# A change to a kernel

A Trainium2 kernel in raw Bass. Each change is traced through the code before it is run; then its result is given, and at the end why.

## The inputs

From the reference program:

~~~python
kernel_name = 'mk_seq_postln_d1_jaxref_r8_0adee2'
~~~

The reference program's inputs, by name, type and shape:

~~~text
L0_attn_x: float32 [4, 1024, 128]
L0_attn_Wq: float32 [128, 128]
L0_attn_Wk: float32 [128, 128]
L0_attn_Wv: float32 [128, 128]
L0_attn_Wo: float32 [128, 128]
L0_attn_Wg1: float32 [128, 8]
L0_attn_Wg2: float32 [8, 128]
L0_attn_ln_w: float32 [128]
L0_attn_ln_b: float32 [128]
L0_ffn_gate_w: float32 [128, 8]
L0_ffn_Wg: float32 [8, 128, 352]
L0_ffn_Wu: float32 [8, 128, 352]
L0_ffn_Wd: float32 [8, 352, 128]
L0_ffn_Sg: float32 [128, 176]
L0_ffn_Su: float32 [128, 176]
L0_ffn_Sd: float32 [176, 128]
~~~

## The kernel

This version passes the check below. Parts that the changes do not touch are left out, as marked.

~~~python
import math
from contextlib import ExitStack
import numpy as np
import concourse.bass as bass
from concourse import mybir
TOKENS, CH, HEADS, HD = 4096, 128, 16, 8
P = 128
H = P // 2
TILES = TOKENS // P
SEQ = 1024
BATCH_TILES = SEQ // P
EPS = 1e-5
U = 4
EXPERTS, TOP, INNER, SHARED = 8, 2, 352, 176
IC = 3
SC = 2
SLOTS = 2 * P
REGION = TOKENS + SLOTS
SLOT_TILES = (TOP * TOKENS + EXPERTS * (SLOTS - 1)) // SLOTS
DUMMY = SLOT_TILES - TOP * TOKENS // SLOTS
ROW = 132
DEST, WEIGHT = 128, 129
R = 4
QUADS = TILES // R
XR, KR, TR, VR, GR = 4, 4, 3, 5, 3
LAST_STEP = TILES + 5
SHARED_FROM = TILES + 1
SPLIT_FROM = 10
FINALS, FT = 8, TILES // 8
DEVIATION_CUTS = (0, 2, 4, 6, 7, 8)
DEVIATION_LAG = 1
FINALS_ON_ACT = 6
YROWS = TOP * TOKENS + (EXPERTS + DUMMY) * SLOTS
FAR_BELOW = -3.0e38
def head_of_turned(f):
    p, r, j = f // H, f % H // 32, f % 32 // HD
    return 2 * (4 * r + j) + p
def constants():
    f = np.float32
    d = HD
    inv = (f(1.0) / np.power(f(10000.0), np.arange(0, d, 2, dtype=f) / f(d))).astype(f)
    ang = (np.arange(SEQ, dtype=f)[:, None] * inv[None, :]).astype(f).astype(np.float64)
    cos = np.concatenate([np.cos(ang), np.cos(ang)], -1)
    sin = np.concatenate([-np.sin(ang), np.sin(ang)], -1)
    tab = lambda a: np.tile(a.reshape(BATCH_TILES, P, d).transpose(1, 0, 2), (1, TOKENS // SEQ, 1)).reshape(P, TILES * d)
    row = np.arange(P)
    tri = (row[:, None] % H) <= np.arange(H)[None, :]
    own = head_of_turned(row)[:, None] == (row[None, :] // HD)
    center = 0.5 * (np.eye(P) - 1.0 / P)
    parts = {"cos": tab(cos), "sin": tab(sin), "tri": tri, "own": own, "center": center, "identity": np.eye(P),
             "spread": (row[:, None] % 32) // HD == np.arange(4)[None, :],
             "countdown": np.tile(EXPERTS - np.arange(EXPERTS)[None, :], (P, 1)),
             "first": np.tile(np.arange(EXPERTS)[None, :] * REGION, (P, 1)),
             "row": np.arange(P)[:, None],
             "small": np.tile(np.array([[CH * EPS, EPS, -0.5]]), (P, 1))}
    at, n = {}, 0
    for k, a in parts.items():
        at[k] = (n, a.shape[1]); n += a.shape[1]
    return np.concatenate([np.asarray(a, f) for a in parts.values()], 1), at
def index_constants():
    p = np.arange(P)[:, None, None]
    pairs = (np.arange(TOP)[None, None, :] * TOKENS + np.arange(TILES)[None, :, None] * P + p).reshape(P, -1)
    return pairs.astype(np.int32)
def pad_rows():
    rows = np.zeros(((EXPERTS + DUMMY) * SLOTS, ROW), np.int32)
    rows[:, DEST] = TOP * TOKENS + np.arange(len(rows))
    return rows.view(np.float32)
def half_constants():
    r = np.arange(P)
    return np.concatenate([np.eye(P), r[:, None] < r[None, :], np.ones((P, P))], 1).astype(np.float16)
_, CONST_AT = constants()
CONST_W = sum(w for _, w in CONST_AT.values())
def build(nc, x, xT, Wqkv, Wg1T, Wg2, Wo, ln, gate_w, Wg, Wu, Wd, Sgu, Sd, consts, halves, indices, pads, out):
    f32, f16, i32, u32 = mybir.dt.float32, mybir.dt.float16, mybir.dt.int32, mybir.dt.uint32
    ALU, ACT, AX = mybir.AluOpType, mybir.ActivationFunctionType, mybir.AxisListType
    ctx = ExitStack()
    with ctx:
        sb = lambda n, s, d=f32: ctx.enter_context(nc.sbuf_tensor(n, s, d))
        ps = lambda n, s, d=f32: ctx.enter_context(nc.psum_tensor(n, s, d))
        sem = lambda n: ctx.enter_context(nc.semaphore(n))
        const_sb = sb("const_sb", [P, CONST_W])
        C = lambda k: const_sb[:, CONST_AT[k][0]:CONST_AT[k][0] + CONST_AT[k][1]]
        half = sb("half", [P, 3 * P], f16)
        earlier_tokens, all_ones = half[:, P:2 * P], half[:, 2 * P:]
        destinations = sb("destinations", [P, TOP * TILES], i32)
        w_raw = sb("w_raw", [P, 3 * P])
        w_qkv = sb("w_qkv", [P, 3 * P])
        w_gate = sb("w_gate", [P, P])
        g1T = sb("g1T", [HD, P])
        g2 = sb("g2", [HD, P])
# ... lines 91 to 106 left out
        roped = sb("roped", [P, KR, 2 * P])
        turned_qk = sb("turned_qk", [P, 2, 2 * P])
        turns = sb("turns", [P, TR, 6 * P])
        v_rows = sb("v_rows", [P, KR, P])
        v_spread = sb("v_spread", [P, VR, 2, 8, 32])
        masked_energies = sb("masked_energies", [P, 2, 2, 512])
        states = sb("states", [P, 2, 2 * P])
        gate_tanh = sb("gate_tanh", [P, GR, P])
        gated_out = sb("gated_out", [P, 2, P])
        squares_out = sb("squares_out", [P, P])
# ... lines 117 to 145 left out
        FFN_LOADS = 16 * (3 + 2 + IC)
# ... lines 147 to 164 left out
        scaled_y = arena[:, n:n + U * 2 * P].rearrange("p (a b n) -> p a b n", a=U, b=2)
        slots_T = sb("slots_T", [P, 2, 2, SLOTS], f16)
        slot_meta = sb("slot_meta", [P, U, 2, 2])
        shared_hidden_T = masked_energies[:, :, :, :]
        shared_silu_T = v_spread[:, 0:4, :, :, :].rearrange("p a c i n -> p (a c i n)").rearrange("p (a c n) -> p a c n", a=2, c=SC)
        x1_flat = x1_rows[:, :, :, :].rearrange("p t c n -> p (t c n)")
        y0 = x1_flat[:, 0:TILES * P].rearrange("p (t c) -> p t c", c=P)
# ... lines 172 to 177 left out
        rows = nc.dram_tensor("rows", [(EXPERTS + 1) * REGION, ROW], f32).ap()
        ydram = nc.dram_tensor("ydram", [YROWS, P], f32).ap()
        b_in = ps("b_in", [P, 512])
        b_turn = ps("b_turn", [P, 1024])
        b_es = ps("b_es", [P, 2, 512])
        b_so = ps("b_so", [P, 1024])
        b_p = ps("b_p", [P, 512])
        state_before, first_half_kv = b_so[:, 384:512], b_so[:, 512:640]
        outT = b_so[:, 640:768]
        gate_ps = b_turn[:, 2 * P:3 * P]
        projected_out = b_p[:, 0:2 * P]
        x1T_ps = b_p[:, 2 * P:3 * P]
        logits_ps = b_p[:, 3 * P:3 * P + R * EXPERTS]
        rank_ps = b_p[:, 3 * P + R * EXPERTS:3 * P + (2 * R + 1) * EXPERTS]
        shared_up_banks = [b_es[:, 0, :], b_es[:, 1, :], b_turn[:, 0:512], b_turn[:, 512:]]
        shared_y = [b_in[:, :], b_so[:, 0:512]]
        slots_T_ps = b_in[:, 0:SLOTS]
        y_ps = b_p[:, 0:SLOTS]
        up_banks = [(b_es[:, 0, :], b_es[:, 1, :], b_so[:, 0:512]), (b_turn[:, 0:512], b_turn[:, 512:], b_so[:, 512:])]
        weights_loaded = sem("weights_loaded")
        x_loaded = sem("x_loaded")
        indices_loaded = sem("indices_loaded")
# ... lines 200 to 203 left out
        setup_dve = sem("setup_dve")
        setup_pool = sem("setup_pool")
# ... lines 206 to 210 left out
        v_done = sem("v_done")
# ... lines 212 to 214 left out
        turned = sem("turned")
        turns_copied = sem("turns_copied")
        gate_tanh_done = sem("gate_tanh_done")
        states_done = sem("states_done")
        states_masked = sem("states_masked")
        attended = sem("attended")
        gated = sem("gated")
        bank_p_written = sem("bank_p_written")
# ... lines 223 to 240 left out
        base_set = sem("base_set")
# ... lines 242 to 274 left out
        energies_done = sem("energies_done")
        masked = [sem(f"masked{r}") for r in range(2)]
# ... lines 277 to 282 left out
        def tile(t):
            return 0 <= t < TILES
        def quad_routed(s):
            t = s - 5
            return t // R if tile(t) and t % R == R - 1 else None
# ... lines 288 to 296 left out
        def exists(t, n=SLOT_TILES):
            return not isinstance(t, int) or 0 <= t < n
        def stage(i, j, lag):
            k = j + lag
            return exists(U * i + k), U * i + k, k % U, i + k // U
# ... lines 302 to 366 left out
        @block.tensor
        def _(pe):
            pe.wait_ge(weights_loaded, 128)
            pe.wait_ge(setup_dve, 6)
            def proj(t):
                if not tile(t):
                    return
                pe.wait_ge(xT_loaded[t % XR], 16 * (t // XR + 1))
                if tile(t - 1):
                    pe.wait_ge(v_done, t)
                x_t = xT_ring[:, t % XR, :]
                nc.tensor.matmul(b_in[:, 0:3 * P], x_t, w_qkv[:, :], start=True, stop=True)
                for c in range(2):
                    for p in range(2):
                        w_half = bass.AP(w_raw, offset=2 * P + p * HD, ap=[[3 * P, P], [2 * HD, HEADS // 2], [1, HD]])
                        mm = nc.tensor.matmul(b_in[H * p:H * p + H, 3 * P + H * c:3 * P + H * c + H], x_t[:, H * c:H * c + H], w_half,
                                              start=True, stop=True, tile_position=(0, H * p))
                mm.then_inc(projected, 1)
            def turn(t):
                if not tile(t):
                    return
                pe.wait_ge(roped_done, t + 1)
                if tile(t - 1):
                    pe.wait_ge(turns_copied, t); pe.wait_ge(gate_tanh_done, t)
                nc.tensor.matmul(gate_ps, w_gate[:, :], xT_ring[:, t % XR, :], start=True, stop=True)
                nc.tensor.transpose(b_turn[:, 0:P], roped[:, t % KR, P:2 * P], C("identity"))
                nc.tensor.transpose(b_turn[:, P:2 * P], roped[:, t % KR, 0:P], C("identity")).then_inc(turned, 1)
            def energies(t):
                if not tile(t):
                    return
                pe.wait_ge(turns_copied, t + 1)
                if tile(t - 1):
                    pe.wait_ge(masked[0], t); pe.wait_ge(masked[1], t)
                for c in range(2):
                    for g in range(4):
                        p, r = g // 2, g % 2
                        own_rows = slice(32 * g, 32 * g + 32)
                        keys = turns[own_rows, t % TR, 4 * P + H * c:4 * P + H * c + H]
                        queries = turns[own_rows, t % TR, 0:4 * P].rearrange("f (j n) -> f j n", j=4)[:, :, H * c:H * c + H]
                        mm = nc.tensor.matmul(b_es[H * p:H * p + H, r, 256 * c:256 * c + 256], keys, queries, start=True, stop=True,
                                              tile_position=(32 * g, H * p))
                mm.then_inc(energies_done, 1)
            def state(t):
                if not tile(t):
                    return
                pe.wait_ge(v_done, t + 1)
                if tile(t - 1):
                    pe.wait_ge(states_masked, t)
                if tile(t - 2):
                    pe.wait_ge(gated, t - 1)
                if t % BATCH_TILES:
                    k = (t - 1) % KR
                    nc.tensor.matmul(state_before, roped[:, k, P:2 * P], v_rows[:, k, :], start=(t % BATCH_TILES == 1), stop=True, skip_group_check=True)
                nc.tensor.matmul(first_half_kv, roped[0:H, t % KR, P:2 * P], v_rows[0:H, t % KR, :], start=True, stop=True).then_inc(states_done, 1)
            def attend(t):
                if not tile(t):
                    return
                pe.wait_ge(states_masked, t + 2 if tile(t + 1) else TILES)
                pe.wait_ge(masked[0], t + 1); pe.wait_ge(masked[1], t + 1)
                first = t % BATCH_TILES == 0
                qT = turns[:, t % TR, 5 * P:6 * P]
                if not first:
                    nc.tensor.matmul(outT, states[:, t % 2, 0:P], qT, start=True, stop=False, skip_group_check=True)
                nc.tensor.matmul(outT[:, H:P], states[:, t % 2, P:2 * P], qT[:, H:P], start=first, stop=False, skip_group_check=True)
                for b in range(2):
                    for c in range(2):
                        for a in range(4):
                            i = 2 * a + b
                            scores = masked_energies[:, t % 2, i // 4, 256 * c + H * (i % 4):256 * c + H * (i % 4) + H]
                            mm = nc.tensor.matmul(outT[32 * a:32 * a + 32, H * c:H * c + H], v_spread[:, t % VR, c, i, :], scores,
                                                  start=False, stop=(b == 1), tile_position=(0, 32 * a), skip_group_check=True)
                mm.then_inc(attended, 1)
            def bank_p(s):
                routed = quad_routed(s - 1)
                if not (tile(s - 2) or tile(s - 5) or routed is not None):
                    return
                if tile(s - 3):
                    pe.wait_ge(x_summed, s - 2)
                if tile(s - 5):
                    pe.wait_ge(x1T_hi_done, s - 4); pe.wait_ge(x1T_lo_done, s - 4)
                if routed is not None:
                    pe.wait_ge(logits_copied, routed + 1)
                if quad_routed(s - 2) is not None:
                    pe.wait_ge(rank_read, quad_routed(s - 2) + 1)
                last = None
                if s == 5:
                    pe.wait_ge(setup_dve, 9)
                if tile(s - 5):
                    t = s - 5
                    o = logits_ps[:, (t % R) * EXPERTS:(t % R + 1) * EXPERTS]
                    xh, xl = x1T[:, 0, t * P:(t + 1) * P], x1T[:, 1, t * P:(t + 1) * P]
                    nc.tensor.matmul(o, xh, router_w_hi[:, :], start=True, stop=False)
                    nc.tensor.matmul(o, xl, router_w_hi[:, :], start=False, stop=False)
                    last = nc.tensor.matmul(o, xh, router_w_lo[:, :], start=False, stop=True)
                if routed is not None:
                    pe.wait_ge(choice_marked, routed + 1)
                    marks = chosen[:, routed % 2, :, :].rearrange("p t e -> p (t e)")
                    nc.tensor.matmul(rank_ps, earlier_tokens, marks, start=True, stop=True)
                    for d in range(1, R + 1):
                        last = nc.tensor.matmul(rank_ps[:, d * EXPERTS:], all_ones, marks[:, 0:(R + 1 - d) * EXPERTS], start=False, stop=True, skip_group_check=True)
                if tile(s - 4):
                    pe.wait_ge(x1_done, s - 3)
                    last = nc.tensor.transpose(x1T_ps, x1_rows[:, s - 4, 0, 0:P], C("identity"))
                if tile(s - 2):
                    pe.wait_ge(gated, s - 1)
                    last = nc.tensor.matmul(projected_out, gated_out[:, s % 2, :], rhs2[:, :], start=True, stop=True)
                last.then_inc(bank_p_written, 1)
# ... lines 474 to 484 left out
            def shared_down(q):
                k = q % 2
                pe.wait_ge(shared_hidden_done, 2 * q + 2)
                if q >= 2:
                    pe.wait_ge(shared_added, q - 1)
                for n in range(4):
                    o = shared_y[k][:, n * P:(n + 1) * P]
                    nc.tensor.matmul(o, shared_hidden_T[:, k, 0, n * P:(n + 1) * P], shared_w_down[:, 0, :], start=True, stop=False)
                    mm = nc.tensor.matmul(o, shared_hidden_T[0:SHARED - P, k, 1, n * P:(n + 1) * P], shared_w_down[0:SHARED - P, 1, :], start=False, stop=True)
                mm.then_inc(shared_y_done, 1)
            def shared(q):
                if q == 0:
                    pe.wait_ge(weights_hi_done, 1); pe.wait_ge(weights_lo_done, 1)
                    pe.wait_ge(weights_padded, 4); pe.wait_ge(ffn_loaded, FFN_LOADS)
                    pe.wait_ge(masked[0], TILES); pe.wait_ge(masked[1], TILES)
                    pe.wait_ge(gate_tanh_done, TILES); pe.wait_ge(turns_copied, TILES)
                    pe.wait_ge(v_done, TILES)
                if q < QUADS:
                    pe.wait_ge(x1T_lo_done, R * q + R); pe.wait_ge(x1T_hi_done, R * q + R)
                    shared_up(q)
                if q:
                    shared_down(q - 1)
            proj(0)
            nc.tensor.matmul(b_p[:, 0:P], C("center"), wo_scaled[:, :], start=True, stop=True)
            nc.tensor.matmul(b_p[:, P:2 * P], g1T[:, :], g2[:, :], start=True, stop=True)
            nc.tensor.matmul(b_p[:, 2 * P:3 * P], ln_b_cols[:, :], wo[:, :], start=True, stop=True).then_inc(setup_products, 1)
            proj(1)
            pe.wait_ge(setup_act, 4)
            turn(0)
            proj(2)
            for s in range(LAST_STEP + 1):
                energies(s)
                state(s)
                bank_p(s)
                proj(s + 3)
                turn(s + 1)
# ... lines 521 to 539 left out
            def expert_of(t):
                return pe.value_load(tile_list[0:1, bass.ds(2 * t + 1, 1)], min_val=0, max_val=EXPERTS - 1)
# ... lines 542 to 578 left out
        def _(act):
# ... lines 580 to 585 left out
            act.wait_ge(weights_loaded, 128)
            nc.scalar.activation(rhs2[:, 0:P], C("center"), ACT.Copy).then_inc(setup_act, 1)
            def silu_qk(t):
                act.wait_ge(projected, t + 1)
                if tile(t - KR):
                    act.wait_ge(cos_done, t - KR + 1); act.wait_ge(sin_done, t - KR + 1)
                nc.scalar.activation(qk[:, t % KR, :], b_in[:, 0:2 * P], ACT.Silu).then_inc(qk_silu_done, 1)
            def v_copy(t):
                if tile(t - KR):
                    act.wait_ge(states_done, t - KR + 2)
                nc.scalar.activation(v_rows[:, t % KR, :], b_in[:, 2 * P:3 * P], ACT.Copy)
                if tile(t - VR):
                    act.wait_ge(attended, t - VR + 1)
                for p in range(2):
                    spread = bass.AP(v_spread, offset=p * H * VR * 512 + (t % VR) * 512 + p * HD,
                                     ap=[[VR * 512, H], [64, 8], [48, 2], [1, HD]])
                    ins = nc.scalar.activation(spread, b_in[H * p:H * p + H, 3 * P:4 * P].rearrange("q (a b d) -> q a b d", b=2, d=HD), ACT.Copy)
                ins.then_inc(v_done, 1)
            def turns_copy(t):
                if not tile(t):
                    return
                act.wait_ge(turned, t + 1)
                if tile(t - TR):
                    act.wait_ge(attended, t - TR + 1)
                for j in range(4):
                    nc.scalar.activation(turns[:, t % TR, j * P:(j + 1) * P], b_turn[:, P:2 * P], ACT.Copy, scale=C("spread")[:, j:j + 1])
                nc.scalar.activation(turns[:, t % TR, 4 * P:6 * P], b_turn[:, 0:2 * P], ACT.Copy).then_inc(turns_copied, 1)
                if tile(t - GR):
                    act.wait_ge(gated, t - GR + 1)
                nc.scalar.activation(gate_tanh[:, t % GR, :], gate_ps, ACT.Tanh, scale=0.5).then_inc(gate_tanh_done, 1)
            def x1T_hi(t):
                if not tile(t):
# ... lines 618 to 641 left out
            def split(e):
                if e < 0:
                    act.wait_ge(ffn_loaded, FFN_LOADS)
                    nc.scalar.activation(shared_hi[:, :, 0:SHARED], shared_staged[:, :, :], ACT.Copy).then_inc(weights_hi_done, 1)
                else:
                    nc.scalar.activation(w_hi[:, e, :, 0:INNER], ffn_staged[:, e, :, :], ACT.Copy).then_inc(weights_hi_done, 1)
            def shared(q):
                for c in range(SC):
# ... lines 650 to 652 left out
                    elif q == 0 and c == 0:
                        act.wait_ge(attended, TILES)
                    nc.scalar.activation(shared_silu_T[:, q % 2, c, :], shared_up_banks[c], ACT.Silu).then_inc(shared_silu_done, 1)
            act.wait_ge(setup_pool, 3)
            silu_qk(0); v_copy(0)
            act.wait_ge(setup_products, 1)
            nc.scalar.activation(w_gate[:, :], b_p[:, P:2 * P], ACT.Copy).then_inc(setup_act, 1)
            nc.scalar.activation(rhs2[:, P:], b_p[:, 0:P], ACT.Copy, scale=math.sqrt(CH)).then_inc(setup_act, 1)
            nc.scalar.activation(bias_row[:, :], b_p[:, 2 * P:3 * P], ACT.Copy).then_inc(setup_act, 1)
            silu_qk(1); v_copy(1)
            turns_copy(0)
# ... lines 664 to 721 left out
        @block.vector
        def _(dve):
            dve.wait_ge(weights_loaded, 128)
            for a in range(2):
                nc.vector.tensor_copy(w_qkv[:, a * P:(a + 1) * P].rearrange("c (p i d) -> c p i d", p=2, d=HD),
                                      w_raw[:, a * P:(a + 1) * P].rearrange("c (i p d) -> c p i d", p=2, d=HD)).then_inc(setup_dve, 1)
            nc.vector.tensor_copy(w_qkv[:, 2 * P:], w_raw[:, 2 * P:]).then_inc(setup_dve, 1)
            nc.vector.tensor_scalar(wo_scaled[:, :], wo[:, :], ln_w_b[:, 0:1], None, ALU.mult).then_inc(setup_dve, 1)
            nc.vector.memset(ones[:, :], 1.0).then_inc(setup_dve, 1)
            dve.wait_ge(setup_dve, 5)
            nc.vector.tensor_scalar(ln_b_cols[:, :], ones[:, :], ln_w_b[:, 1:2], None, ALU.mult).then_inc(setup_dve, 1)
            def rope_cos(t):
                if not tile(t):
                    return
                dve.wait_ge(qk_silu_done, t + 1)
                if tile(t - KR):
                    dve.wait_ge(turned, t - KR + 1)
                    dve.wait_ge(states_done, t - KR + 2)
                cos = const_sb[:, CONST_AT["cos"][0] + t * HD:CONST_AT["cos"][0] + (t + 1) * HD].unsqueeze(1).broadcast_to([P, 2 * HEADS, HD])
                nc.vector.tensor_tensor(roped[:, t % KR, :].rearrange("p (h d) -> p h d", d=HD),
                                        qk[:, t % KR, :].rearrange("p (h d) -> p h d", d=HD), cos, ALU.mult).then_inc(cos_done, 1)
            def rope_add(t):
                if not tile(t):
                    return
                dve.wait_ge(cos_done, t + 1); dve.wait_ge(sin_done, t + 1)
                nc.vector.tensor_tensor(roped[:, t % KR, :], roped[:, t % KR, :], turned_qk[:, t % 2, :], ALU.add).then_inc(roped_done, 1)
            def mask(t, r):
                if not tile(t):
                    return
                dve.wait_ge(energies_done, t + 1)
                if tile(t - 2):
                    dve.wait_ge(attended, t - 1)
                tri = C("tri").unsqueeze(1).broadcast_to([P, 8, H])
                nc.vector.tensor_tensor(masked_energies[:, t % 2, r, :].rearrange("p (b n) -> p b n", n=H),
                                        b_es[:, r, :].rearrange("p (b n) -> p b n", n=H), tri, ALU.mult).then_inc(masked[r], 1)
            def mask_states(t):
                if not tile(t):
                    return
                dve.wait_ge(states_done, t + 1)
                if tile(t - 2):
                    dve.wait_ge(attended, t - 1)
                if t % BATCH_TILES:
                    nc.vector.tensor_tensor(states[:, t % 2, :].rearrange("p (a n) -> p a n", a=2), b_so[:, 384:640].rearrange("p (a n) -> p a n", a=2),
                                            C("own").unsqueeze(1).broadcast_to([P, 2, P]), ALU.mult).then_inc(states_masked, 1)
                else:
                    nc.vector.tensor_tensor(states[:, t % 2, P:2 * P], first_half_kv, C("own"), ALU.mult).then_inc(states_masked, 1)
            def gate(t):
                if not tile(t):
                    return
                dve.wait_ge(attended, t + 1); dve.wait_ge(gate_tanh_done, t + 1)
                if tile(t - 2):
                    dve.wait_ge(bank_p_written, t - 1)
                nc.vector.scalar_tensor_tensor(out=gated_out[:, t % 2, :], in0=gate_tanh[:, t % GR, :], scalar=1.0, in1=outT,
                                               op0=ALU.add, op1=ALU.mult).then_inc(gated, 1)
            def add_x(t):
                if not tile(t):
                    return
                if t % R == 0:
                    dve.wait_ge(x_biased, t // R + 1)
                dve.wait_ge(powers_done, t + 1)
                if tile(t - 2):
                    dve.wait_ge(x1_done, t - 1)
                nc.vector.scalar_tensor_tensor(out=x_plus[:, t % 2, :], in0=projected_out[:, P:2 * P], scalar=rstd[:, t % 2, 0:1], in1=x_sb[:, t, :],
                                               op0=ALU.mult, op1=ALU.add).then_inc(x_summed, 1)
            def x1_shifted(t):
                if not tile(t):
                    return
                dve.wait_ge(powers_done, t + 2); dve.wait_ge(x1_moments, t + 1)
                nc.vector.scalar_tensor_tensor(out=x1_shift[:, t % 2:t % 2 + 1], in0=stat[:, 1 - t % 2, 1:2], scalar=-1.0, in1=rstd[:, 1 - t % 2, 1:2],
                                               op0=ALU.mult, op1=ALU.mult).then_inc(x1_shift_done, 1)
            def x_stats(t):
                if not tile(t):
                    return
                dve.wait_ge(x_summed, t + 1)
                nc.vector.bn_stats(moment_parts[:, t % 2, :], x_plus[:, t % 2, :]).then_inc(x1_stats, 1)
# ... lines 797 to 865 left out
                chain(nc.vector.tensor_tensor(pair_counts[:, :], base[:, :], C("first"), ALU.subtract))
# ... lines 867 to 874 left out
                chain(nc.vector.tensor_scalar(ended[:, :], tile_sums[3][:, :], C("row"), None, ALU.is_le))
# ... lines 876 to 878 left out
                chain(nc.vector.tensor_tensor(entry[:, 2:3], C("row"), entry[:, 1:2], ALU.subtract))
# ... lines 880 to 886 left out
            rope_cos(2)
            nc.vector.tensor_copy(base[:, :], C("first")).then_inc(base_set, 1)
            nc.vector.tensor_copy(router_w_hi[:, :], router_w[:, :]).then_inc(setup_dve, 1)
            dve.wait_ge(setup_dve, 7); dve.wait_ge(base_set, 1)
            nc.vector.tensor_tensor(router_w_lo[:, :], router_w[:, :], router_w_hi[:, :], ALU.subtract).then_inc(setup_dve, 1)
            nc.vector.memset(chosen[:, :, R, :], 0.0).then_inc(setup_dve, 1)
            nc.vector.memset(w_hi_rows[:, :, INNER:], 0.0).then_inc(weights_padded, 1)
            nc.vector.memset(w_lo_rows[:, :, INNER:], 0.0).then_inc(weights_padded, 1)
            nc.vector.memset(shared_hi[:, :, SHARED:], 0.0).then_inc(weights_padded, 1)
            nc.vector.memset(shared_lo[:, :, SHARED:], 0.0).then_inc(weights_padded, 1)
            dve.wait_ge(indices_loaded, 16); dve.wait_ge(setup_pool, 3)
            nc.vector.tensor_copy(x1_rows[:, :, :, DEST:DEST + 1].bitcast(i32), destinations[:, :].rearrange("p (t c) -> p t c", c=TOP).unsqueeze(3)).then_inc(destinations_set, 1)
            for s in range(LAST_STEP + 1):
                mask_states(s)
                rope_add(s + 2)
                for r in range(2):
                    mask(s, r)
                add_x(s - 2)
                x1_shifted(s - 3)
                x_stats(s - 2)
                if quad_routed(s - 1) is not None:
# ... lines 908 to 973 left out
        def _(pool):
            nc.gpsimd.memset(silu_warm[:, :], 0.0).then_inc(warm_zeroed, 1)
            nc.gpsimd.memset(v_spread[:, :, :, :, :], 0.0).then_inc(setup_pool, 1)
            nc.gpsimd.memset(stat[:, :, :], 1.0).then_inc(setup_pool, 1)
            nc.gpsimd.memset(x1_rows[:, :, :, P:], 0.0).then_inc(setup_pool, 1)
            pool.wait_ge(weights_loaded, 128)
            def rope_sin(t):
                if not tile(t):
                    return
                pool.wait_ge(qk_silu_done, t + 1)
                if tile(t - 2):
                    pool.wait_ge(roped_done, t - 1)
                sin = const_sb[:, CONST_AT["sin"][0] + t * HD:CONST_AT["sin"][0] + (t + 1) * HD].rearrange("p (s d) -> p s d", s=2)
                sin = sin.unsqueeze(1).broadcast_to([P, 2 * HEADS, 2, HD // 2])
                swapped = bass.AP(qk, offset=(t % KR) * 2 * P + HD // 2, ap=[[KR * 2 * P, P], [HD, 2 * HEADS], [-(HD // 2), 2], [1, HD // 2]])
                nc.gpsimd.tensor_tensor(turned_qk[:, t % 2, :].rearrange("p (h s d) -> p h s d", s=2, d=HD // 2), swapped, sin, ALU.mult).then_inc(sin_done, 1)
            def powers(s):
                if not (tile(s - 2) or tile(s - 3)):
                    return
                if tile(s - 2):
                    pool.wait_ge(squares_summed, s - 1)
                if tile(s - 3):
                    pool.wait_ge(x1_moments, s - 2)
                if tile(s - 5):
                    pool.wait_ge(x1_done, s - 4)
                small = C("small")
                nc.gpsimd.tensor_tensor(var_eps[:, :], bass.AP(stat, offset=3 * (s % 2), ap=[[6, P], [2, 2]]), small[:, 0:2], ALU.add).then_inc(var_eps_done, 1)
                pool.wait_ge(var_eps_done, s - 1)
                nc.gpsimd.tensor_tensor(rstd[:, s % 2, :], var_eps[:, :], small[:, 2:3].broadcast_to([P, 2]), ALU.pow).then_inc(powers_done, 1)
            def scatter(t, c):
                if t % R == 0 and c == 0:
                    pool.wait_ge(placed, t // R + 1); pool.wait_ge(weighed, t // R + 1); pool.wait_ge(destinations_set, 1)
                nc.gpsimd.indirect_dma_start(out=rows, out_offset=bass.IndirectOffsetOnAxis(ap=place[:, t // R, c, t % R:t % R + 1], axis=0),
                                             in_=x1_rows[:, t, c, :], in_offset=None).then_inc(rows_scattered[t % R], 16)
            def bias(g):
                if g == 0:
                    pool.wait_ge(x_loaded, 64); pool.wait_ge(setup_act, 4)
                xq = x_sb[:, R * g:R * g + R, :]
                nc.gpsimd.tensor_tensor(xq, xq, bias_row[:, :].unsqueeze(1).broadcast_to([P, R, P]), ALU.add).then_inc(x_biased, 1)
            def split(e):
                pool.wait_ge(weights_hi_done, e + 2)
                if e < 0:
                    nc.gpsimd.tensor_tensor(shared_lo[:, :, 0:SHARED], shared_staged[:, :, :], shared_hi[:, :, 0:SHARED], ALU.subtract).then_inc(weights_lo_done, 1)
                else:
                    nc.gpsimd.tensor_tensor(w_lo[:, e, :, 0:INNER], ffn_staged[:, e, :, :], w_hi[:, e, :, 0:INNER], ALU.subtract).then_inc(weights_lo_done, 1)
            for t in range(3):
                rope_sin(t)
            ready = []
            for s in range(LAST_STEP + 1):
# ... lines 1023 to 1025 left out
                powers(s)
                if first is not None:
                    scatter(first, 1)
                rope_sin(s + 3)
                if s % R == 0 and tile(s):
                    bias(s // R)
                if s > SPLIT_FROM and (s - SPLIT_FROM) % 2 == 1 and (s - SPLIT_FROM) // 2 <= EXPERTS:
# ... lines 1033 to 1037 left out
            def scatter_results(j, n):
                pool.wait_ge(table_made, 1); pool.wait_ge(yscaled[j], n)
                for b in range(2):
                    nc.gpsimd.indirect_dma_start(out=ydram, out_offset=bass.IndirectOffsetOnAxis(ap=slot_meta[:, j, b, 0:1].bitcast(u32), axis=0),
# ... lines 1042 to 1064 left out
def kernel(**inputs):
# ... lines 1066 to 1079 left out
    for name, array in data.items():
        array = _np.ascontiguousarray(array)
        arrays["in_" + name] = array
        args[name] = nc.dram_tensor("in_" + name, array.shape, _mybir.dt.from_np(array.dtype), kind="ExternalInput").ap()
    out = nc.dram_tensor("out_0", (TOKENS, CH), _mybir.dt.float32, kind="ExternalOutput").ap()
# ... lines 1085 to 1088 left out
~~~

## The check

Each version is built for the chip and then run in the instruction-level simulator with its race detector on. The run must end, and the outputs must be finite and agree with the reference within bounds. A version can fail by a data race, a semaphore race, a deadlock, NaN or inf, wrong values, a read of memory that it has not written, or a refusal by the build. The simulator fills memory that was never written with NaN and refuses most reads of bytes that still belong to an earlier tile.

## Change 1, to the kernel above

~~~diff
--- before.py
+++ after.py
@@ -22,7 +22,7 @@
 DEST, WEIGHT = 128, 129
 R = 4
 QUADS = TILES // R
-XR, KR, TR, VR, GR = 4, 4, 3, 5, 3
+XR, KR, TR, VR, GR, SR = 4, 4, 3, 5, 3, 3
 LAST_STEP = TILES + 5
 SHARED_FROM = TILES + 1
 SPLIT_FROM = 10
@@ -32,9 +32,6 @@
 FINALS_ON_ACT = 6
 YROWS = TOP * TOKENS + (EXPERTS + DUMMY) * SLOTS
 FAR_BELOW = -3.0e38
-def head_of_turned(f):
-    p, r, j = f // H, f % H // 32, f % 32 // HD
-    return 2 * (4 * r + j) + p
 def constants():
     f = np.float32
     d = HD
@@ -45,7 +42,7 @@
     tab = lambda a: np.tile(a.reshape(BATCH_TILES, P, d).transpose(1, 0, 2), (1, TOKENS // SEQ, 1)).reshape(P, TILES * d)
     row = np.arange(P)
     tri = (row[:, None] % H) <= np.arange(H)[None, :]
-    own = head_of_turned(row)[:, None] == (row[None, :] // HD)
+    own = (row[:, None] // HD) == (row[None, :] // HD)
     center = 0.5 * (np.eye(P) - 1.0 / P)
     parts = {"cos": tab(cos), "sin": tab(sin), "tri": tri, "own": own, "center": center, "identity": np.eye(P),
              "spread": (row[:, None] % 32) // HD == np.arange(4)[None, :],
@@ -84,7 +81,6 @@
         earlier_tokens, all_ones = half[:, P:2 * P], half[:, 2 * P:]
         destinations = sb("destinations", [P, TOP * TILES], i32)
         w_raw = sb("w_raw", [P, 3 * P])
-        w_qkv = sb("w_qkv", [P, 3 * P])
         w_gate = sb("w_gate", [P, P])
         g1T = sb("g1T", [HD, P])
         g2 = sb("g2", [HD, P])
@@ -107,10 +103,11 @@
         roped = sb("roped", [P, KR, 2 * P])
         turned_qk = sb("turned_qk", [P, 2, 2 * P])
         turns = sb("turns", [P, TR, 6 * P])
-        v_rows = sb("v_rows", [P, KR, P])
+        v_rows = sb("v_rows", [P, KR, 2, P])
         v_spread = sb("v_spread", [P, VR, 2, 8, 32])
-        masked_energies = sb("masked_energies", [P, 2, 2, 512])
-        states = sb("states", [P, 2, 2 * P])
+        masked_energies = sb("masked_energies", [P, 2, 4, 256])
+        products = sb("products", [P, 2, 2, P])
+        states = sb("states", [P, SR, P])
         gate_tanh = sb("gate_tanh", [P, GR, P])
         gated_out = sb("gated_out", [P, 2, P])
         squares_out = sb("squares_out", [P, P])
@@ -165,7 +162,7 @@
         scaled_y = arena[:, n:n + U * 2 * P].rearrange("p (a b n) -> p a b n", a=U, b=2)
         slots_T = sb("slots_T", [P, 2, 2, SLOTS], f16)
         slot_meta = sb("slot_meta", [P, U, 2, 2])
-        shared_hidden_T = masked_energies[:, :, :, :]
+        shared_hidden_T = masked_energies[:, :, :, :].rearrange("p a b n -> p a (b n)").rearrange("p a (c n) -> p a c n", c=SC)
         shared_silu_T = v_spread[:, 0:4, :, :, :].rearrange("p a c i n -> p (a c i n)").rearrange("p (a c n) -> p a c n", a=2, c=SC)
         x1_flat = x1_rows[:, :, :, :].rearrange("p t c n -> p (t c n)")
         y0 = x1_flat[:, 0:TILES * P].rearrange("p (t c) -> p t c", c=P)
@@ -178,22 +175,22 @@
         rows = nc.dram_tensor("rows", [(EXPERTS + 1) * REGION, ROW], f32).ap()
         ydram = nc.dram_tensor("ydram", [YROWS, P], f32).ap()
         b_in = ps("b_in", [P, 512])
-        b_turn = ps("b_turn", [P, 1024])
-        b_es = ps("b_es", [P, 2, 512])
-        b_so = ps("b_so", [P, 1024])
+        b_turn = ps("b_turn", [P, 512])
+        b_es = ps("b_es", [P, 4, 512])
+        b_o = ps("b_o", [P, 512])
         b_p = ps("b_p", [P, 512])
-        state_before, first_half_kv = b_so[:, 384:512], b_so[:, 512:640]
-        outT = b_so[:, 640:768]
+        products_ps = b_es[:, 3, 256:512]
+        outT = b_o[:, 0:P]
         gate_ps = b_turn[:, 2 * P:3 * P]
         projected_out = b_p[:, 0:2 * P]
         x1T_ps = b_p[:, 2 * P:3 * P]
         logits_ps = b_p[:, 3 * P:3 * P + R * EXPERTS]
         rank_ps = b_p[:, 3 * P + R * EXPERTS:3 * P + (2 * R + 1) * EXPERTS]
-        shared_up_banks = [b_es[:, 0, :], b_es[:, 1, :], b_turn[:, 0:512], b_turn[:, 512:]]
-        shared_y = [b_in[:, :], b_so[:, 0:512]]
+        shared_up_banks = [b_es[:, n, :] for n in range(4)]
+        shared_y = [b_in[:, :], b_turn[:, :]]
         slots_T_ps = b_in[:, 0:SLOTS]
         y_ps = b_p[:, 0:SLOTS]
-        up_banks = [(b_es[:, 0, :], b_es[:, 1, :], b_so[:, 0:512]), (b_turn[:, 0:512], b_turn[:, 512:], b_so[:, 512:])]
+        up_banks = [(b_es[:, 0, :], b_es[:, 1, :], b_es[:, 2, :]), (b_es[:, 3, :], b_turn[:, :], b_o[:, :])]
         weights_loaded = sem("weights_loaded")
         x_loaded = sem("x_loaded")
         indices_loaded = sem("indices_loaded")
@@ -215,8 +212,9 @@
         turned = sem("turned")
         turns_copied = sem("turns_copied")
         gate_tanh_done = sem("gate_tanh_done")
-        states_done = sem("states_done")
-        states_masked = sem("states_masked")
+        products_done = sem("products_done")
+        products_masked = sem("products_masked")
+        state_added = sem("state_added")
         attended = sem("attended")
         gated = sem("gated")
         bank_p_written = sem("bank_p_written")
@@ -367,7 +365,6 @@
         @block.tensor
         def _(pe):
             pe.wait_ge(weights_loaded, 128)
-            pe.wait_ge(setup_dve, 6)
             def proj(t):
                 if not tile(t):
                     return
@@ -375,12 +372,12 @@
                 if tile(t - 1):
                     pe.wait_ge(v_done, t)
                 x_t = xT_ring[:, t % XR, :]
-                nc.tensor.matmul(b_in[:, 0:3 * P], x_t, w_qkv[:, :], start=True, stop=True)
+                nc.tensor.matmul(b_in[:, 0:3 * P], x_t, w_raw[:, :], start=True, stop=True)
                 for c in range(2):
-                    for p in range(2):
-                        w_half = bass.AP(w_raw, offset=2 * P + p * HD, ap=[[3 * P, P], [2 * HD, HEADS // 2], [1, HD]])
-                        mm = nc.tensor.matmul(b_in[H * p:H * p + H, 3 * P + H * c:3 * P + H * c + H], x_t[:, H * c:H * c + H], w_half,
-                                              start=True, stop=True, tile_position=(0, H * p))
+                    for h in range(2):
+                        w_half = w_raw[:, 2 * P:].rearrange("k (g h n) -> k g h n", g=4, h=2)[:, :, h, :]
+                        mm = nc.tensor.matmul(b_in[H * h:H * h + H, 3 * P + H * c:3 * P + H * c + H], x_t[:, H * c:H * c + H], w_half,
+                                              start=True, stop=True, tile_position=(0, H * h))
                 mm.then_inc(projected, 1)
             def turn(t):
                 if not tile(t):
@@ -396,45 +393,42 @@
                     return
                 pe.wait_ge(turns_copied, t + 1)
                 if tile(t - 1):
-                    pe.wait_ge(masked[0], t); pe.wait_ge(masked[1], t)
+                    pe.wait_ge(masked[0], t); pe.wait_ge(products_masked, t)
                 for c in range(2):
-                    for g in range(4):
-                        p, r = g // 2, g % 2
-                        own_rows = slice(32 * g, 32 * g + 32)
-                        keys = turns[own_rows, t % TR, 4 * P + H * c:4 * P + H * c + H]
-                        queries = turns[own_rows, t % TR, 0:4 * P].rearrange("f (j n) -> f j n", j=4)[:, :, H * c:H * c + H]
-                        mm = nc.tensor.matmul(b_es[H * p:H * p + H, r, 256 * c:256 * c + 256], keys, queries, start=True, stop=True,
-                                              tile_position=(32 * g, H * p))
+                    keys = [turns[32 * g:32 * g + 32, t % TR, 4 * P + H * c:4 * P + H * c + H] for g in range(4)]
+                    queries = [turns[32 * g:32 * g + 32, t % TR, 0:4 * P].rearrange("f (j n) -> f j n", j=4) for g in range(4)]
+                    for h in range(2):
+                        for g in range(4):
+                            mm = nc.tensor.matmul(b_es[H * h:H * h + H, g, P * c:P * c + P], keys[g], queries[g][:, 2 * h:2 * h + 2, H * c:H * c + H],
+                                                  start=True, stop=True, tile_position=(32 * g, H * h))
                 mm.then_inc(energies_done, 1)
-            def state(t):
+            def products_of(t):
                 if not tile(t):
                     return
                 pe.wait_ge(v_done, t + 1)
                 if tile(t - 1):
-                    pe.wait_ge(states_masked, t)
-                if tile(t - 2):
-                    pe.wait_ge(gated, t - 1)
-                if t % BATCH_TILES:
-                    k = (t - 1) % KR
-                    nc.tensor.matmul(state_before, roped[:, k, P:2 * P], v_rows[:, k, :], start=(t % BATCH_TILES == 1), stop=True, skip_group_check=True)
-                nc.tensor.matmul(first_half_kv, roped[0:H, t % KR, P:2 * P], v_rows[0:H, t % KR, :], start=True, stop=True).then_inc(states_done, 1)
+                    pe.wait_ge(products_masked, t)
+                k = t % KR
+                nc.tensor.matmul(products_ps, roped[:, k, P:2 * P], v_rows[:, k, :, :].rearrange("p a n -> p (a n)"), start=True, stop=True).then_inc(products_done, 1)
             def attend(t):
                 if not tile(t):
                     return
-                pe.wait_ge(states_masked, t + 2 if tile(t + 1) else TILES)
+                pe.wait_ge(products_masked, t + 1)
                 pe.wait_ge(masked[0], t + 1); pe.wait_ge(masked[1], t + 1)
+                if tile(t - 1):
+                    pe.wait_ge(gated, t)
                 first = t % BATCH_TILES == 0
                 qT = turns[:, t % TR, 5 * P:6 * P]
                 if not first:
-                    nc.tensor.matmul(outT, states[:, t % 2, 0:P], qT, start=True, stop=False, skip_group_check=True)
-                nc.tensor.matmul(outT[:, H:P], states[:, t % 2, P:2 * P], qT[:, H:P], start=first, stop=False, skip_group_check=True)
-                for b in range(2):
+                    pe.wait_ge(state_added, t - t // BATCH_TILES)
+                    nc.tensor.matmul(outT, states[:, t % SR, :], qT, start=True, stop=False, skip_group_check=True)
+                nc.tensor.matmul(outT[:, H:P], products[:, t % 2, 1, :], qT[:, H:P], start=first, stop=False, skip_group_check=True)
+                for j in range(2):
                     for c in range(2):
-                        for a in range(4):
-                            i = 2 * a + b
-                            scores = masked_energies[:, t % 2, i // 4, 256 * c + H * (i % 4):256 * c + H * (i % 4) + H]
-                            mm = nc.tensor.matmul(outT[32 * a:32 * a + 32, H * c:H * c + H], v_spread[:, t % VR, c, i, :], scores,
-                                                  start=False, stop=(b == 1), tile_position=(0, 32 * a), skip_group_check=True)
+                        for g in range(4):
+                            scores = masked_energies[:, t % 2, g, P * c + H * j:P * c + H * j + H]
+                            mm = nc.tensor.matmul(outT[32 * g:32 * g + 32, H * c:H * c + H], v_spread[:, t % VR, c, 2 * g + j, :], scores,
+                                                  start=False, stop=(j == 1), tile_position=(0, 32 * g), skip_group_check=True)
                 mm.then_inc(attended, 1)
             def bank_p(s):
                 routed = quad_routed(s - 1)
@@ -450,7 +444,7 @@
                     pe.wait_ge(rank_read, quad_routed(s - 2) + 1)
                 last = None
                 if s == 5:
-                    pe.wait_ge(setup_dve, 9)
+                    pe.wait_ge(setup_dve, 6)
                 if tile(s - 5):
                     t = s - 5
                     o = logits_ps[:, (t % R) * EXPERTS:(t % R + 1) * EXPERTS]
@@ -505,6 +499,7 @@
                 if q:
                     shared_down(q - 1)
             proj(0)
+            pe.wait_ge(setup_dve, 3)
             nc.tensor.matmul(b_p[:, 0:P], C("center"), wo_scaled[:, :], start=True, stop=True)
             nc.tensor.matmul(b_p[:, P:2 * P], g1T[:, :], g2[:, :], start=True, stop=True)
             nc.tensor.matmul(b_p[:, 2 * P:3 * P], ln_b_cols[:, :], wo[:, :], start=True, stop=True).then_inc(setup_products, 1)
@@ -514,7 +509,7 @@
             proj(2)
             for s in range(LAST_STEP + 1):
                 energies(s)
-                state(s)
+                products_of(s)
                 bank_p(s)
                 proj(s + 3)
                 turn(s + 1)
@@ -592,14 +587,14 @@
                 nc.scalar.activation(qk[:, t % KR, :], b_in[:, 0:2 * P], ACT.Silu).then_inc(qk_silu_done, 1)
             def v_copy(t):
                 if tile(t - KR):
-                    act.wait_ge(states_done, t - KR + 2)
-                nc.scalar.activation(v_rows[:, t % KR, :], b_in[:, 2 * P:3 * P], ACT.Copy)
+                    act.wait_ge(products_done, t - KR + 1)
+                nc.scalar.activation(v_rows[:, t % KR, 0, :], b_in[:, 2 * P:3 * P], ACT.Copy)
+                nc.scalar.activation(v_rows[0:H, t % KR, 1, :], b_in[0:H, 2 * P:3 * P], ACT.Copy)
                 if tile(t - VR):
                     act.wait_ge(attended, t - VR + 1)
-                for p in range(2):
-                    spread = bass.AP(v_spread, offset=p * H * VR * 512 + (t % VR) * 512 + p * HD,
-                                     ap=[[VR * 512, H], [64, 8], [48, 2], [1, HD]])
-                    ins = nc.scalar.activation(spread, b_in[H * p:H * p + H, 3 * P:4 * P].rearrange("q (a b d) -> q a b d", b=2, d=HD), ACT.Copy)
+                for h in range(2):
+                    spread = bass.AP(v_spread, offset=h * H * VR * 512 + (t % VR) * 512 + 2 * h * HD, ap=[[VR * 512, H], [64, 8], [32 + HD, 2], [1, HD]])
+                    ins = nc.scalar.activation(spread, b_in[H * h:H * h + H, 3 * P:4 * P].rearrange("q (a b d) -> q a b d", b=2, d=HD), ACT.Copy)
                 ins.then_inc(v_done, 1)
             def turns_copy(t):
                 if not tile(t):
@@ -653,7 +648,7 @@
                     elif q == 0 and c == 0:
                         act.wait_ge(attended, TILES)
                     nc.scalar.activation(shared_silu_T[:, q % 2, c, :], shared_up_banks[c], ACT.Silu).then_inc(shared_silu_done, 1)
-            act.wait_ge(setup_pool, 3)
+            act.wait_ge(setup_pool, 4)
             silu_qk(0); v_copy(0)
             act.wait_ge(setup_products, 1)
             nc.scalar.activation(w_gate[:, :], b_p[:, P:2 * P], ACT.Copy).then_inc(setup_act, 1)
@@ -722,13 +717,9 @@
         @block.vector
         def _(dve):
             dve.wait_ge(weights_loaded, 128)
-            for a in range(2):
-                nc.vector.tensor_copy(w_qkv[:, a * P:(a + 1) * P].rearrange("c (p i d) -> c p i d", p=2, d=HD),
-                                      w_raw[:, a * P:(a + 1) * P].rearrange("c (i p d) -> c p i d", p=2, d=HD)).then_inc(setup_dve, 1)
-            nc.vector.tensor_copy(w_qkv[:, 2 * P:], w_raw[:, 2 * P:]).then_inc(setup_dve, 1)
             nc.vector.tensor_scalar(wo_scaled[:, :], wo[:, :], ln_w_b[:, 0:1], None, ALU.mult).then_inc(setup_dve, 1)
             nc.vector.memset(ones[:, :], 1.0).then_inc(setup_dve, 1)
-            dve.wait_ge(setup_dve, 5)
+            dve.wait_ge(setup_dve, 2)
             nc.vector.tensor_scalar(ln_b_cols[:, :], ones[:, :], ln_w_b[:, 1:2], None, ALU.mult).then_inc(setup_dve, 1)
             def rope_cos(t):
                 if not tile(t):
@@ -736,7 +727,7 @@
                 dve.wait_ge(qk_silu_done, t + 1)
                 if tile(t - KR):
                     dve.wait_ge(turned, t - KR + 1)
-                    dve.wait_ge(states_done, t - KR + 2)
+                    dve.wait_ge(products_done, t - KR + 1)
                 cos = const_sb[:, CONST_AT["cos"][0] + t * HD:CONST_AT["cos"][0] + (t + 1) * HD].unsqueeze(1).broadcast_to([P, 2 * HEADS, HD])
                 nc.vector.tensor_tensor(roped[:, t % KR, :].rearrange("p (h d) -> p h d", d=HD),
                                         qk[:, t % KR, :].rearrange("p (h d) -> p h d", d=HD), cos, ALU.mult).then_inc(cos_done, 1)
@@ -748,23 +739,20 @@
             def mask(t, r):
                 if not tile(t):
                     return
-                dve.wait_ge(energies_done, t + 1)
+                dve.wait_ge(products_done if r else energies_done, t + 1)
                 if tile(t - 2):
                     dve.wait_ge(attended, t - 1)
-                tri = C("tri").unsqueeze(1).broadcast_to([P, 8, H])
-                nc.vector.tensor_tensor(masked_energies[:, t % 2, r, :].rearrange("p (b n) -> p b n", n=H),
-                                        b_es[:, r, :].rearrange("p (b n) -> p b n", n=H), tri, ALU.mult).then_inc(masked[r], 1)
-            def mask_states(t):
-                if not tile(t):
-                    return
-                dve.wait_ge(states_done, t + 1)
+                tri = C("tri").unsqueeze(1).unsqueeze(1).broadcast_to([P, 2, 4, H])
+                nc.vector.tensor_tensor(masked_energies[:, t % 2, 2 * r:2 * r + 2, :].rearrange("p c (b n) -> p c b n", n=H),
+                                        b_es[:, 2 * r:2 * r + 2, 0:256].rearrange("p c (b n) -> p c b n", n=H), tri, ALU.mult).then_inc(masked[r], 1)
+            def mask_products(t):
+                if not tile(t):
+                    return
+                dve.wait_ge(products_done, t + 1)
                 if tile(t - 2):
-                    dve.wait_ge(attended, t - 1)
-                if t % BATCH_TILES:
-                    nc.vector.tensor_tensor(states[:, t % 2, :].rearrange("p (a n) -> p a n", a=2), b_so[:, 384:640].rearrange("p (a n) -> p a n", a=2),
-                                            C("own").unsqueeze(1).broadcast_to([P, 2, P]), ALU.mult).then_inc(states_masked, 1)
-                else:
-                    nc.vector.tensor_tensor(states[:, t % 2, P:2 * P], first_half_kv, C("own"), ALU.mult).then_inc(states_masked, 1)
+                    dve.wait_ge(attended, t - 1); dve.wait_ge(state_added, t - 1 - (t - 1) // BATCH_TILES)
+                nc.vector.tensor_tensor(products[:, t % 2, :, :], products_ps.rearrange("p (a n) -> p a n", a=2),
+                                        C("own").unsqueeze(1).broadcast_to([P, 2, P]), ALU.mult).then_inc(products_masked, 1)
             def gate(t):
                 if not tile(t):
                     return
@@ -887,20 +875,20 @@
             rope_cos(2)
             nc.vector.tensor_copy(base[:, :], C("first")).then_inc(base_set, 1)
             nc.vector.tensor_copy(router_w_hi[:, :], router_w[:, :]).then_inc(setup_dve, 1)
-            dve.wait_ge(setup_dve, 7); dve.wait_ge(base_set, 1)
+            dve.wait_ge(setup_dve, 4); dve.wait_ge(base_set, 1)
             nc.vector.tensor_tensor(router_w_lo[:, :], router_w[:, :], router_w_hi[:, :], ALU.subtract).then_inc(setup_dve, 1)
             nc.vector.memset(chosen[:, :, R, :], 0.0).then_inc(setup_dve, 1)
             nc.vector.memset(w_hi_rows[:, :, INNER:], 0.0).then_inc(weights_padded, 1)
             nc.vector.memset(w_lo_rows[:, :, INNER:], 0.0).then_inc(weights_padded, 1)
             nc.vector.memset(shared_hi[:, :, SHARED:], 0.0).then_inc(weights_padded, 1)
             nc.vector.memset(shared_lo[:, :, SHARED:], 0.0).then_inc(weights_padded, 1)
-            dve.wait_ge(indices_loaded, 16); dve.wait_ge(setup_pool, 3)
+            dve.wait_ge(indices_loaded, 16); dve.wait_ge(setup_pool, 4)
             nc.vector.tensor_copy(x1_rows[:, :, :, DEST:DEST + 1].bitcast(i32), destinations[:, :].rearrange("p (t c) -> p t c", c=TOP).unsqueeze(3)).then_inc(destinations_set, 1)
             for s in range(LAST_STEP + 1):
-                mask_states(s)
                 rope_add(s + 2)
                 for r in range(2):
                     mask(s, r)
+                mask_products(s)
                 add_x(s - 2)
                 x1_shifted(s - 3)
                 x_stats(s - 2)
@@ -974,6 +962,7 @@
         def _(pool):
             nc.gpsimd.memset(silu_warm[:, :], 0.0).then_inc(warm_zeroed, 1)
             nc.gpsimd.memset(v_spread[:, :, :, :, :], 0.0).then_inc(setup_pool, 1)
+            nc.gpsimd.memset(v_rows[:, :, 1, :], 0.0).then_inc(setup_pool, 1)
             nc.gpsimd.memset(stat[:, :, :], 1.0).then_inc(setup_pool, 1)
             nc.gpsimd.memset(x1_rows[:, :, :, P:], 0.0).then_inc(setup_pool, 1)
             pool.wait_ge(weights_loaded, 128)
@@ -987,6 +976,18 @@
                 sin = sin.unsqueeze(1).broadcast_to([P, 2 * HEADS, 2, HD // 2])
                 swapped = bass.AP(qk, offset=(t % KR) * 2 * P + HD // 2, ap=[[KR * 2 * P, P], [HD, 2 * HEADS], [-(HD // 2), 2], [1, HD // 2]])
                 nc.gpsimd.tensor_tensor(turned_qk[:, t % 2, :].rearrange("p (h s d) -> p h s d", s=2, d=HD // 2), swapped, sin, ALU.mult).then_inc(sin_done, 1)
+            def add_state(t):
+                if not tile(t) or (t + 1) % BATCH_TILES == 0:
+                    return
+                pool.wait_ge(products_masked, t + 1)
+                if tile(t + 1 - SR):
+                    pool.wait_ge(attended, t + 2 - SR)
+                to = states[:, (t + 1) % SR, :]
+                if t % BATCH_TILES == 0:
+                    nc.gpsimd.tensor_copy(to, products[:, t % 2, 0, :]).then_inc(state_added, 1)
+                else:
+                    pool.wait_ge(state_added, t - t // BATCH_TILES)
+                    nc.gpsimd.tensor_tensor(to, states[:, t % SR, :], products[:, t % 2, 0, :], ALU.add).then_inc(state_added, 1)
             def powers(s):
                 if not (tile(s - 2) or tile(s - 3)):
                     return
@@ -1026,6 +1027,7 @@
                 powers(s)
                 if first is not None:
                     scatter(first, 1)
+                add_state(s)
                 rope_sin(s + 3)
                 if s % R == 0 and tile(s):
                     bias(s // R)
~~~

### Trace

1. Hunks in order.
- `SR=3` is added; `head_of_turned` and `w_qkv` go; `own` becomes head == head in natural order.
- `v_rows` becomes [P,4,2,P], `masked_energies` [P,2,4,256], `products` is new, `states` becomes [P,3,P].
- `shared_hidden_T` is a new view. PSUM is `b_in`, `b_turn` (512), `b_es` (4 banks), `b_o`, `b_p`; `products_ps`, `outT`, `shared_up_banks`, `shared_y`, `up_banks` move.
- Semaphores `products_done`, `products_masked`, `state_added` replace two old ones; `setup_dve` is renumbered and `setup_pool` rises to 4.
- PE: `proj`, `energies`, `products_of`, `attend`. ACT: `v_copy`. DVE: `rope_cos`, `mask`, `mask_products`. Pool: a memset of `v_rows` and `add_state`.

2. Space. PSUM banks: 1+1+4+1+1 = 8, exactly the 8 of the PSUM page. SBUF per partition: -1536 (`w_qkv`), +2048 (`v_rows`), +2048 (`products`), -512 (`states`) = +2048 bytes. Growth is small and the total cannot be formed.

3. Head layout. `w_raw` goes in directly, so feature f belongs to head f//8 in `roped`. After `turn`, row group g holds heads 4g..4g+3, and `spread` column j picks head 4g+j. `energies` writes `b_es[H*h.., g, P*c..]` from `queries[g][:, 2*h:2*h+2, ...]`, giving head 4g+2h+j' at column 128c+64j'+n. Each output is [64,128].
For V, `w_half` takes columns 32g+16h+(0..15), so `b_in` column 384+64c+16g+8j+d on partitions 64h.. is head 4g+2h+j. The spread address is 64a+40b+16h with a=4c+g and b=j: index i=2g+j, column 16h+8j. `attend` uses `v_spread[:, t % VR, c, 2 * g + j, :]` against scores g, 128c+64j, and lands on row 32g+16h+8j+d. That is natural order, what `outT` had before (old head 4a+2b+p). The remaining columns stay zero from the memset, since the written places repeat every use. Layout agrees.

4. State arithmetic. `products_ps` = K^T [V, V of the first 64 rows]; 256 columns at 256:512 of bank 3 stay in one bank. Rows 64..127 of `v_rows[:, k, 1, :]` must be zero: the Pool memset is increment 2, and ACT waits `setup_pool, 4` before `v_copy(0)`, so the later PE read through `v_done` is covered. `own` now has natural heads on both axes, matching natural K rows. In `attend`, t=0 and t=8 skip `states` and start with `outT[:, H:P]`; `start=first` clears the bits of the whole bank, so later start=False writes into columns 0:64 overwrite. For t=1, `states[:,1]` starts the whole tile, then the first-half product adds to columns 64:128. Correct values follow.

5. Counters of `state_added`. `add_state` skips t=7,15,23,31, so adds for tiles below t number t - t//8.
- attend(1) needs 1; attend(9) needs 9-1=8: adds 0..6 and 8, eight. attend(31) needs 28: 0..30 less three skips, 28.
- mask_products(2) needs 1 (add 0); mask_products(9) needs 8-1=7, and tile 7 has no add; mask_products(31) needs 30-3=27.
All match.

6. Slot reuse in `states`. add_state(2) writes slot 0, with `attended` >= 1: tile 0 read nothing. add_state(3) writes slot 1, read by attend(1) and add_state(1); it waits `attended` 2 and `state_added` 3. At t=8 the copy has no `state_added` wait. Does it overtake add_state(6), which reads slot 0, the slot being written? It waits `products_masked` 9, and mask_products(8) itself waited `state_added` 7-0=7, which includes add 6. Closed by that line, without leaning on Pool order.

7. `products` reuse: mask_products(t) waits `attended, t - 1` and the add of t-2; both readers are covered. `v_rows` and `roped` slots are free at `products_done, t - KR + 1`, which is products_of(t-4) finished; the old extra tile is unneeded since K and V of t-1 are no longer read at t.

8. Bank 3 of `b_es`. It holds energies g=3 in 0:256 and products in 256:512. Can DVE read while PE writes products? mask(t,0) reads banks 0 and 1; mask(t,1) waits `products_done`. energies(t+1) waits `masked[0]` and `products_masked`, but not `masked[1]`: mask(t,1) precedes mask_products(t) on DVE, and the Trainium skill's VectorE page calls for the pipe to empty before the next op starts, with the PSUM page naming the queue strict FIFO. So `products_masked` covers it. The products' start=True clears bits, not data, and no energies accumulate. Row tiles: each bank g now has only row group 32g, so different row tiles never share one.

9. `b_o`: attend(t) waits `gated, t`, so gate(t-1) has read `outT`. The calls of `attend` and `gate` are left out. bank_p(s) already waits gated s-1, so with attend(s-1) after it the wait adds nothing new.

10. Deadlock. Pool step s: powers(s), add_state(s), rope_sin(s+3). rope_sin(s+3) now sits behind mask_products(s). DVE step s begins with rope_add(s+2), needing rope_sin(s+2) from Pool step s-1, which needs mask_products(s-1) and attended s-2, both earlier. mask_products(s) needs add_state(s-2), Pool step s-2. On PE, energies(s) and products_of(s) need mask_products(s-1). No cycle appears.

11. `setup_dve`: wo_scaled 1, ones 2, ln_b_cols 3, router hi 4, lo 5, chosen 6. The waits 2, 3, 4 and 6 fit. Of the weights proj(0) needs only `w_raw`, under `weights_loaded`.

12. Shared and expert phases. shared(0) writes all of `b_es` without naming `products_masked`; bank_p(33) has waited gated 32, which follows attend(31), which waited `products_masked` 32. `shared_y[1]` on `b_turn` is covered by `gate_tanh_done` and `turns_copied`. `shared_hidden_T` is [P,2,2,512] as before. For `up_banks`, the first set formerly held the `shared_y[1]` bank and now the second does, so a wait placed before the first set still precedes it; `experts`, `shared_add` and `shared_up` are partly left out.

13. Operands: `mask` reads two banks with three free dimensions; Pool touches only SBUF; ACT partition starts are 0 and 64. All legal.

14. Weighing: no fault was found. The riskiest access is the products write sharing bank 3 with energies that DVE reads, closed by `dve.wait_ge(products_done if r else energies_done, t + 1)` and `pe.wait_ge(products_masked, t)`. The forecast is a pass, with the unseen expert waits as residue.

Verdict before the run: it passes the check (chance of passing: 84 in 100).

### Result

The version passed the check. It also gave the right result on a Trainium2 chip.

## Why change 1 passed

A near version failed with a data race:

~~~text
PsumBankConflict: PSUM bank conflict (core 0): DVE READ(b_es) and the earlier PE WRITE(b_es) both use PSUM bank 5, partitions 0-31, and nothing orders them: the earlier instruction is PE instruction #38 and engine DVE is only synchronized with PE instructions through #37.
Prior Instruction I-573 :  PE Matmult wait:S[v_done]>=1 out=[dt.float32@b_es_set+1792:[[2048, 128], [1, 256]]] in=[dt.float32@v_rows_set:[[1024, 128], [1, 256]], dt.float32@roped_set+128:[[1024, 128], [1, 128]]] start_tensor_calc=True stop_tensor_calc=True tile_size=(128, 128) tile_position=(0, 0)  update:S[products_done]++1
[cut]
~~~

From that version to this one:

~~~diff
--- before.py
+++ after.py
@@ -394,5 +394,5 @@
                 pe.wait_ge(turns_copied, t + 1)
                 if tile(t - 1):
-                    pe.wait_ge(masked[0], t); pe.wait_ge(masked[1], t)
+                    pe.wait_ge(masked[0], t); pe.wait_ge(products_masked, t)
                 for c in range(2):
                     keys = [turns[32 * g:32 * g + 32, t % TR, 4 * P + H * c:4 * P + H * c + H] for g in range(4)]
@@ -740,5 +740,5 @@
                 if not tile(t):
                     return
-                dve.wait_ge(energies_done, t + 1)
+                dve.wait_ge(products_done if r else energies_done, t + 1)
                 if tile(t - 2):
                     dve.wait_ge(attended, t - 1)
~~~

The weak place is the fourth bank of `b_es`. Energies for g=3 fill columns 0:256 and `products_ps = b_es[:, 3, 256:512]` fills the rest. Disjoint columns give no protection: the PSUM page of the Trainium skill says two engines may not use one bank and quadrant at once.

PE issues `energies(t)` and then `products_of(t)`. `mask(t, 1)` reads bank 3, so it must come after the products matmul as well. `dve.wait_ge(products_done if r else energies_done, t + 1)` ensures that. The near version waited only on `energies_done`. Its message shows the result: the `b_es` write at offset 1792 = 3*512 + 256 is the products matmul, PE instruction #38, while DVE was synchronized only through #37. `wait:S[v_done]>=1` points to tile 0. The reader is not printed in full; likely it is `mask(0, 1)`.

The other changed wait guards the opposite direction. `mask_products(t)` reads bank 3 after both masks, so `masked[1]` would not hold back `energies(t+1)`; `pe.wait_ge(products_masked, t)` does. A version with only that wait wrong is not run.

The state ring also holds: `mask_products(8)` waits for `state_added` 7, which includes the last Pool reader of slot 0, `add_state(6)`, before the copy at t=8 overwrites it; the other reader, `attend(6)`, is covered by the copy's wait for `attended` 7.

The trace in hindsight. Step 8 decided it, and step 14 named both lines.

Step 8 has two false statements. "each bank g now has only row group 32g, so different row tiles never share one": bank 3 also takes the products matmul, which the message prints as `tile_size=(128, 128) tile_position=(0, 0)`. The VectorE page "calls for the pipe to empty before the next op starts": it adds that an op that is not held starts earlier. The remaining support is the strict FIFO of the PSUM page.

The other counts recompute: 2048 bytes, 8 banks, `state_added` 28 and 27.

Steps 9, 10 and 12 rested on left-out lines: the `attend` and `gate` calls, part of the Pool loop, and the shared and expert waits. The simulator pass settles those orders for the checker; the chip gave the right result in its run.

To carry over. When a second matmul output moves into a PSUM bank and quadrant whose other columns another engine reads, check that every reader of that bank and quadrant waits for the last write issued there before it, and that the next write waits for the last reader.
